# A change to a kernel

A Trainium2 kernel in raw Bass. Each change is traced through the code before it is run; then its result is given, and at the end why.

## The inputs

From the reference program:

~~~python
kernel_name = 'mk_sandwich_d1_jaxref_r8_8b87e7'
~~~

The reference program's inputs, by name, type and shape:

~~~text
L0_attn_hidden_states: float32 [2, 512, 512]
L0_attn_Wq_a: float32 [512, 192]
L0_attn_q_a_ln_w: float32 [192]
L0_attn_Wq_b: float32 [192, 6144]
L0_attn_Wkv_a: float32 [512, 128]
L0_attn_kv_a_ln_w: float32 [64]
L0_attn_Wkv_b: float32 [64, 8192]
L0_attn_Wo: float32 [4096, 512]
L0_ffn_w1q: float32 [1376, 128]
L0_ffn_a1: float32 [2, 512]
L0_ffn_b1: float32 [1376, 2]
L0_ffn_w3q: float32 [1376, 128]
L0_ffn_a3: float32 [2, 512]
L0_ffn_b3: float32 [1376, 2]
L0_ffn_w2q: float32 [512, 344]
L0_ffn_a2: float32 [2, 1376]
L0_ffn_b2: float32 [512, 2]
~~~

## The kernel

This version passes the check below. Parts that the changes do not touch are left out, as marked.

~~~python
import concourse.bass as bass
from concourse import mybir
import numpy as np
F32 = mybir.dt.float32
F32R = mybir.dt.float32r
ALU = mybir.AluOpType
ACT = mybir.ActivationFunctionType
AX = mybir.AxisListType
P = 128
BATCH, SEQ, D = 2, 512, 512
TOK = BATCH * SEQ
TB = TOK // P
QB = SEQ // P
DC = D // P
H, PAIRS = 32, 16
RQ, RKV = 192, 64
NOPE, ROPE, VD = 128, 64, 128
HR = ROPE // 2
LAT = RQ + RKV + ROPE
SCALE = float(NOPE + ROPE) ** -0.5
LN_EPS, RMS_EPS = 1e-5, 1e-6
BIG = 3.0e38
XB = 5
TQ = (4, XB)
UNITS = 2 * QB
PU = BATCH * UNITS
HID, RANK = 1376, 2
FOLD = 4
W2C = HID // FOLD
RT = (W2C + P - 1) // P
RROWS = [min(P, W2C - P * r) for r in range(RT)]
SQ_COLS = 2 * 2 * P + 2 * RKV + 2 * 2 * ROPE
SV_COLS = 2 * RKV + 2 * D
LORA_SCALE = 0.5
CST_BYTES = 4 * (3 * SEQ + 8)
# ... lines 36 to 40 left out
    def take(self, name, shape, dt=F32):
        t = self.nc.alloc_sbuf_tensor_at(name, shape, dt, offset=self.at)
        self.at += (4 * int(np.prod(shape[1:])) + 31) // 32 * 32
        assert self.at <= self.end, (name, self.at, self.end)
        return t
def build(nc, x_d, wa_d, lnw_d, cst_d, kcs_d, sq_d, sv_d, w13_d, bs_d, a13_d, a2_d, w2_d, b2_d, out_d):
    wvo_d = nc.dram_tensor("wvo_scratch", [PAIRS, P, D], F32, kind="Internal").ap()
# ... lines 48 to 50 left out
    ident = keep.take("ident", [P, P])
    keep_eps = keep.take("eps", [P, 8])
    cst = keep.take("cst", [P, 3 * SEQ + 8])
# ... lines 54 to 104 left out
    x1 = pro.take("x1", [P, TB, D])
    xn2 = pro.take("xn2", [P, D])
    fold = pro.take("fold", [P, P])
    xn2t = pro.take("xn2t", [P, DC, P])
    xft = pro.take("xft", [P, TOK])
# ... lines 110 to 116 left out
    ffn = Map(nc, start + 4 * P + 32 + CST_BYTES, late)
# ... lines 118 to 121 left out
    xf_lo = ffn.take("xf_lo", [P, TOK], F32R)
    b2 = ffn.take("b2", [P, D])
    a2 = ffn.take("a2", [P, RT, FOLD, 32])
    l2 = ffn.take("l2", [P, 2, SEQ])
    sg = ffn.take("sg", [P, 2, SEQ])
    ff2 = Map(nc, top - 4 * 2 * PAIRS * D, top)
    gu = ff2.take("gu", [P, 8, SEQ])
    fs = ff2.take("fs", [P, 2, RT, SEQ])
    fs_hi = ff2.take("fs_hi", [P, 2, RT, SEQ], F32R)
    fs_lo = ff2.take("fs_lo", [P, 2, RT, SEQ], F32R)
    ff3 = Map(nc, late, late + 28 * 1024)
    wd = ff3.take("wd", [P, RT, D])
    wd_hi = ff3.take("wd_hi", [P, RT, D], F32R)
    wd_lo = ff3.take("wd_lo", [P, RT, D], F32R)
    z2 = ff3.take("z2", [P, 2, D])
    yo = ff3.take("yo", [P, 2, D])
    st3 = ff3.take("st3", [P, 2, 16])
    bank = [nc.alloc_psum_tensor(f"bank{i}", [P, 512], F32) for i in range(8)]
    def sems(phase, words):
        return Semaphores((n, nc.alloc_semaphore(f"{phase}_{n}")) for n in words.split())
    f = sems("first", """eps_set table_set stats_made_raw ident_zero ident_made wa_in lnw_in cst_in kcs_in stats_made std_made rstd_made xn_made
        x_turned xt_hi_made xt_split wa_hi_made wa_split lat_made squares_summed std_rms_made rstd_rms_made
        qn_made krot_parts kvn_made qk_turned qk_hi_made qk_split""")
    x_in = [nc.alloc_semaphore(f"x_in{t}") for t in range(TB)]
    a = sems("attention", """sq_in sv_in wq_made wq_hi_made wq_split q_made q_rotated pe_added qt_hi_made qt_split
        s_made s_masked exp_made p_turned p_moved o_made rinv_made rb_made r_made r_moved o_scaled
        wvo_made wvo_moved wvo_out""")
    c = sems("projection", """rstd2_made xn2_made wv_in0 wv_in1 wv_in2 wv_hi_made wv_split o_hi_made o_split o_used y_made x1_in w13_in bs_in a13_in
        dve_step act_step std1_made z_made std2_made fold_made y_turned xt2_moved xf_moved lp_made lp_hi_made lp_split""")
    g = sems("forward", """wd_in b2_in a2_in w_hi_made w_split xf_hi_made xf_split bs_hi_made bs_split bs_fixed wd_hi_made wd_split
        gate_made up_made silu_made gu_made la_made fold_added fs_hi_made fs_split l2_made
        y_made std_made z_made dve_step out_made out_sent""")
    xb = x_d.rearrange("b (t p) d -> (b t) p d", p=P)
    ob = out_d.rearrange("b (t p) d -> (b t) p d", p=P)
    block = nc.Block()
    with block:
        @block.sync
        def _(sp):
            sp.dma_start(xa[:, 0, :], xb[0]).then_inc(x_in[0], 16)
            sp.dma_start(wa[:, :, :], wa_d).then_inc(f.wa_in, 16)
            for t in range(1, 4):
                sp.dma_start(xa[:, t, :], xb[t]).then_inc(x_in[t], 16)
            sp.dma_start(lnw[:, :], lnw_d).then_inc(f.lnw_in, 16)
            sp.dma_start(kcs[:, :, :, :], kcs_d).then_inc(f.kcs_in, 16)
            sp.dma_start(sq[:, :], sq_d[0]).then_inc(a.sq_in, 16)
            for t in range(4, TB):
                sp.dma_start(xa[:, t, :], xb[t]).then_inc(x_in[t], 16)
            sp.dma_start(cst[:, :], cst_d).then_inc(f.cst_in, 16)
            sp.dma_start(sv[:, :], sv_d[0]).then_inc(a.sv_in, 16)
            with nc.sync.Fori(0, PAIRS - 1) as p:
                sp.wait_ge(a.wq_split, p + 1)
                sp.dma_start(sq[:, :], sq_d[bass.ds(p + 1, 1)].rearrange("a p n -> p (a n)")).then_inc(a.sq_in, 16)
                sp.wait_ge(a.wvo_made, p + 1)
                sp.dma_start(sv[:, :], sv_d[bass.ds(p + 1, 1)].rearrange("a p n -> p (a n)")).then_inc(a.sv_in, 16)
                sp.wait_ge(a.wvo_moved, p + 1)
                sp.dma_start(wvo_d[bass.ds(p, 1)].rearrange("a p n -> p (a n)"), vs[:, :]).then_inc(a.wvo_out, 16)
            sp.wait_ge(a.q_made, 4 * PAIRS)
            for k in range(PAIRS // 2):
                if k == 3:
                    sp.wait_ge(a.wvo_moved, PAIRS)
                    sp.dma_start(wvo_d[PAIRS - 1], vs[:, :]).then_inc(a.wvo_out, 16)
                if k >= 3:
                    sp.wait_ge(c.wv_split, k - 2)
                if k == PAIRS // 2 - 1:
                    sp.wait_ge(a.wvo_out, 16 * PAIRS)
                sp.dma_start(wv_raw[:, k % 3, :, :], wvo_d[2 * k:2 * k + 2].rearrange("a p n -> p a n"))\
                  .then_inc((c.wv_in0, c.wv_in1, c.wv_in2)[k % 3], 16)
            sp.wait_ge(a.o_scaled, 2 * PAIRS)
            sp.dma_start(x1[:, :, :], xb.rearrange("t p d -> p t d")).then_inc(c.x1_in, 16)
            sp.dma_start(w13[:, :, :], w13_d).then_inc(c.w13_in, 16)
            sp.dma_start(a13[:, :, :], a13_d).then_inc(c.a13_in, 16)
            sp.dma_start(bs[:, :], bs_d).then_inc(c.bs_in, 16)
            sp.wait_ge(c.o_used, 2 * TB)
            sp.dma_start(a2[:, :, :, :], a2_d).then_inc(g.a2_in, 16)
            sp.dma_start(wd[:, :, :], w2_d).then_inc(g.wd_in, 16)
            sp.dma_start(b2[:, :], b2_d).then_inc(g.b2_in, 16)
            for t in range(TB):
                sp.wait_ge(g.out_made, t + 1)
                sp.dma_start(ob[t], yo[:, t % 2, :]).then_inc(g.out_sent, 16)
                if t + 1 < TB:
                    sp.wait_ge(g.out_sent, 16 * (t + 1))
            sp.wait_ge(g.out_sent, 16 * TB)
        @block.gpsimd
        def _(pool):
            nc.gpsimd.memset(ident[:, :], 0.0).then_inc(f.ident_zero, 1)
            pool.wait_ge(f.ident_zero, 1)
            nc.gpsimd.affine_select(out=ident[:, :], in_=ident[:, :], compare_op=ALU.not_equal, fill=1.0,
                                    base=0, pattern=[[-1, P]], channel_multiplier=1).then_inc(f.ident_made, 1)
            for k in range(DC):
                pool.wait_ge(f.wa_hi_made, k + 1)
                nc.gpsimd.tensor_tensor(wa_lo[:, k, :], wa[:, k, :], wa_hi[:, k, :].bitcast(F32), ALU.subtract)\
                  .then_inc(f.wa_split, 1)
            def add_rotated(gi, h, spread_before=None):
                if spread_before is not None:
                    pool.wait_ge(a.rb_made, spread_before)
# ... lines 217 to 228 left out
            def body(p, first=False, last=False):
                for h in range(2):
                    add_rotated(4 * p + 2 + h, h, 2 * p if h == 0 and not first else None)
                spread(2 * p, 4 * p + 4, first)
                if not last:
                    for h in range(2):
                        add_rotated(4 * p + 4 + h, h, 2 * p + 1 if h == 0 else None)
                spread(2 * p + 1, 4 * p + (4 if last else 6))
# ... lines 237 to 253 left out
        def _(act):
# ... lines 255 to 293 left out
            def split_weights(k):
                act.wait_ge((c.wv_in0, c.wv_in1, c.wv_in2)[k % 3], 16 * (k // 3 + 1))
                for q in (2 * k, 2 * k + 1):
                    last = nc.scalar.activation(wv[:, PAIRS - 1 - q, 0, :], wv_raw[:, k % 3, q % 2, :], ACT.Copy)
                last.then_inc(c.wv_hi_made, 1)
            def split_output(t, hh):
                if t:
                    act.wait_ge(c.o_used, 2 * t + hh - 1)
                if hh:
                    act.wait_ge(a.o_scaled, 2 * PAIRS - (1 if t < QB else 0))
                nc.scalar.activation(o_s[:, hh, 0, :, :], ot[:, t, 8 * hh:8 * hh + 8, :], ACT.Copy)\
                  .then_inc(c.o_hi_made, 1)
            def lora_hi(u):
                act.wait_ge(c.lp_made, u + 1)
                nc.scalar.activation(lg[0:96, u * P:(u + 1) * P], bank[4][0:96, 0:P], ACT.Copy,
                                     scale=cst[0:96, 3 * SEQ:3 * SEQ + 1])
                nc.scalar.activation(lu[0:96, u * P:(u + 1) * P], bank[4][0:96, 0:P], ACT.Copy,
                                     scale=cst[0:96, 3 * SEQ + 1:3 * SEQ + 2]).then_inc(c.lp_hi_made, 1)
            def body(p, first=False, last=False):
                for k in range(PU):
                    if last and k in (9, 10, 11):
                        split_weights(k - 9)
                    if last and k == 13:
                        split_output(0, 0)
                    move_p(PU * p + k, k, 2 * p - 1 + k // UNITS if k % UNITS == 0 and not first else None)
                    n = k + 2
                    if n < PU:
                        exponent(PU * p + n, n, first and n < 4, 2 * p if n == UNITS and not first else None)
                    elif not last:
                        exponent(PU * p + n, n - PU, False, 2 * p + 1 if n == PU else None)
                    if k == 1 and not last:
                        weights_hi(p + 1)
                    if k in (2, 4):
                        h = (k - 2) // 2
                        query_hi(4 * p + 2 + h, 1, h, None if first else PU * (p - 1) + UNITS + QB * (h + 1))
                    if k in (10, 12) and not last:
                        h = (k - 10) // 2
                        query_hi(4 * p + 4 + h, 0, h, PU * p + QB * (h + 1))
                    if k == 5 and not first:
                        move_r(2 * p - 1)
                    if k == 12:
                        move_r(2 * p, first)
                    if k == 9:
                        act.wait_ge(a.wvo_made, p + 1)
                        if not first:
                            act.wait_ge(a.wvo_out, 16 * p)
                        nc.scalar.activation(vs[:, :], bank[XB][:, :], ACT.Copy).then_inc(a.wvo_moved, 1)
# ... lines 341 to 346 left out
            for t in range(TB + 4):
# ... lines 348 to 372 left out
                if t == 0:
                    act.wait_ge(f.wa_in, 16)
                    for k in range(DC):
                        nc.scalar.activation(wa_hi[:, k, :], wa[:, k, :], ACT.Copy).then_inc(f.wa_hi_made, 1)
                if t + 1 < TB:
                    deviation(t + 1)
# ... lines 379 to 385 left out
            with nc.scalar.Fori(1, PAIRS - 1) as p:
                body(p)
            body(PAIRS - 1, last=True)
            act.wait_ge(a.o_made, 2 * PAIRS)
            split_weights(3)
            move_r(2 * PAIRS - 1)
            for k in range(4, PAIRS // 2):
                if k == PAIRS // 2 - 1:
                    act.wait_ge(a.o_scaled, 2 * PAIRS)
                split_weights(k)
            for t in range(TB + 2):
                if t < TB:
                    split_output(t, 1)
                if 0 <= t - 2:
                    u = t - 2
                    act.wait_ge(c.y_turned, u + 1)
                    if u:
                        act.wait_ge(c.lp_made, u)
                    nc.scalar.activation(xn2t[:, :, :], bank[2][:, :].rearrange("p (c n) -> p c n", c=DC), ACT.Copy)
                    nc.scalar.activation(xft[:, u * P:(u + 1) * P], bank[3][:, 0:P], ACT.Copy).then_inc(c.xt2_moved, 1)
                if 0 <= t - 1 < TB:
                    u = t - 1
                    act.wait_ge(c.dve_step, 7 * u + 2)
                    nc.scalar.activation(st2[:, 8:9], st2[:, 7:8], ACT.Sqrt, bias=eps_ln).then_inc(c.std1_made, 1)
                    act.wait_ge(c.dve_step, 7 * u + 4)
                    if u:
                        act.wait_ge(c.y_turned, u)
                    nc.scalar.activation(xn2[:, :], bank[u % 2][:, :], ACT.Identity, scale=st2[:, 9:10],
                                         bias=st2[:, 10:11]).then_inc(c.z_made, 1)
                    act.wait_ge(c.dve_step, 7 * u + 7)
                    nc.scalar.activation(st2[:, 8:9], st2[:, 7:8], ACT.Sqrt, bias=eps_ln).then_inc(c.std2_made, 1)
                if t + 1 < TB:
                    split_output(t + 1, 0)
                if 0 <= t - 3 < TB - 2:
                    lora_hi(t - 3)
                if t == 4:
                    act.wait_ge(c.o_used, 6)
                    act.wait_ge(c.o_split, 6)
                    act.wait_ge(c.w13_in, 16)
                if t in (4, 5):
                    nc.scalar.activation(w13_hi[:, t - 4, :], w13[:, t - 4, :], ACT.Copy).then_inc(g.w_hi_made, 1)
                if t == 6:
                    act.wait_ge(c.o_split, 10)
                    act.wait_ge(c.bs_in, 16)
                    nc.scalar.activation(bs_s[:, :], bs[:, :], ACT.Copy).then_inc(g.bs_hi_made, 1)
                    nc.scalar.activation(xf_hi[:, 0:SEQ], xft[:, 0:SEQ], ACT.Copy).then_inc(g.xf_hi_made, 1)
            lora_hi(TB - 2)
            def down_hi(hf, r):
                n = RROWS[r]
                act.wait_ge(g.fold_added, 3 * (3 * hf + r + 1))
                nc.scalar.activation(fs_hi[0:n, hf, r, :], fs[0:n, hf, r, :], ACT.Copy).then_inc(g.fs_hi_made, 1)
            for hf in range(2):
                for n in range(12):
                    G, rows = 12 * hf + n, RROWS[n // FOLD]
                    act.wait_ge(g.gate_made, G + 1)
                    if G >= 2:
                        act.wait_ge(g.gu_made, G - 1)
                    nc.scalar.activation(sg[0:rows, G % 2, :], bank[5 + G % 2][0:rows, :], ACT.Silu)\
                      .then_inc(g.silu_made, 1)
                    if G == 1:
                        lora_hi(TB - 1)
                        nc.scalar.activation(xf_hi[:, SEQ:TOK], xft[:, SEQ:TOK], ACT.Copy).then_inc(g.xf_hi_made, 1)
                    if G == 5:
                        act.wait_ge(g.wd_in, 16)
                        nc.scalar.activation(wd_hi[:, :, :], wd[:, :, :], ACT.Copy).then_inc(g.wd_hi_made, 1)
                    if n in (7, 11):
                        down_hi(hf, n // FOLD - 1)
                down_hi(hf, RT - 1)
                act.wait_ge(g.la_made, RT * (hf + 1))
                nc.scalar.activation(l2[:, hf, :], bank[3][:, :], ACT.Copy, scale=LORA_SCALE).then_inc(g.l2_made, 1)
            for t in range(TB):
                act.wait_ge(g.dve_step, 5 * t + 2)
                nc.scalar.activation(st3[:, t % 2, 8:9], st3[:, t % 2, 7:8], ACT.Sqrt, bias=eps_ln)\
                  .then_inc(g.std_made, 1)
                act.wait_ge(g.dve_step, 5 * t + 4)
                nc.scalar.activation(z2[:, t % 2, :], bank[t % 2][:, :], ACT.Identity, scale=st3[:, t % 2, 9:10],
                                     bias=st3[:, t % 2, 10:11]).then_inc(g.z_made, 1)
        @block.vector
        def _(dve):
# ... lines 465 to 473 left out
            def rotate_swapped(gi, h, first=False):
# ... lines 475 to 477 left out
                G = bank[6 + h]
# ... lines 479 to 508 left out
            def split_weights(k):
                dve.wait_ge(c.wv_hi_made, k + 1)
                for q in (2 * k, 2 * k + 1):
                    last = nc.vector.tensor_tensor(wv[:, PAIRS - 1 - q, 1, :], wv_raw[:, k % 3, q % 2, :],
                                                   wv[:, PAIRS - 1 - q, 0, :].bitcast(F32), ALU.subtract)
                last.then_inc(c.wv_split, 1)
            def split_output(t, hh):
                dve.wait_ge(c.o_hi_made, 2 * t + hh + 1)
                nc.vector.tensor_tensor(o_s[:, hh, 1, :, :], ot[:, t, 8 * hh:8 * hh + 8, :],
                                        o_s[:, hh, 0, :, :].bitcast(F32), ALU.subtract).then_inc(c.o_split, 1)
            def lora_lo(u):
                dve.wait_ge(c.lp_hi_made, u + 1)
                for k, l in enumerate((lg, lu)):
                    last = nc.vector.scalar_tensor_tensor(l[64:96, u * P:(u + 1) * P], bank[4][64:96, 0:P],
                                                          cst[64:96, 3 * SEQ + k:3 * SEQ + k + 1],
                                                          l[64:96, u * P:(u + 1) * P].bitcast(F32),
                                                          ALU.mult, ALU.subtract)
                last.then_inc(c.lp_split, 1)
            def body(p, first=False, last=False):
                for k in range(PU):
                    if last and k in (10, 11, 12):
                        split_weights(k - 10)
                    if last and k == 14:
                        split_output(0, 0)
                    n = k + 2
                    if n < PU or not last:
                        mask_and_max(PU * p + n, n % PU)
                    if k == 2 and not last:
                        weights_lo(p + 1)
                    b, r, gi = (1, k, 4 * p + 2) if k < UNITS else (0, k - UNITS, 4 * p + 4)
                    if k < UNITS or not last:
                        if r == 1:
                            rotate_swapped(gi + 1, 1)
                        if r in (0, 2):
                            rotate_own(gi + r // 2, r // 2)
                        if r in (3, 5):
                            query_lo(gi + r // 2 - 1, b, r // 2 - 1)
                        if r == 7 and not last:
                            rotate_swapped(gi + 2, 0)
                    if k == 6 and not first:
                        scale_o(2 * p - 1, p - 1, 1)
                    if k == 13:
                        scale_o(2 * p, p, 0)
                    if k == 7:
                        invert(2 * p, 0, first)
                    if k == 15:
                        invert(2 * p + 1, 1)
# ... lines 556 to 625 left out
            with nc.vector.Fori(1, PAIRS - 1) as p:
                body(p)
            body(PAIRS - 1, last=True)
            split_weights(3)
            scale_o(2 * PAIRS - 1, PAIRS - 1, 1)
            steps = [0]
            def step(ins, sem):
                steps[0] += 1
                ins.then_inc(sem, 1)
                dve.wait_ge(sem, steps[0])
            def statistics(st, src, sem):
                step(nc.vector.bn_stats(st[:, 0:6], src), sem)
                step(nc.vector.bn_aggr(st[:, 6:8], st[:, 0:6]), sem)
            for k in range(4, PAIRS // 2):
                split_weights(k)
            for t in range(TB + 2):
                if 0 <= t - 1 < TB:
                    dve.wait_ge(c.y_made, t)
                    statistics(st2, bank[(t - 1) % 2][:, :], c.dve_step)
                if t < TB:
                    split_output(t, 1)
                if 0 <= t - 1 < TB:
                    u = t - 1
                    dve.wait_ge(c.std1_made, u + 1)
                    step(nc.vector.reciprocal(st2[:, 9:10], st2[:, 8:9]), c.dve_step)
                    step(nc.vector.tensor_scalar(st2[:, 10:11], st2[:, 6:7], st2[:, 9:10], -1.0, ALU.mult, ALU.mult),
                         c.dve_step)
                    dve.wait_ge(c.z_made, u + 1)
                    if u == 0:
                        dve.wait_ge(c.x1_in, 16)
                    step(nc.vector.tensor_tensor(x1[:, u, :], x1[:, u, :], xn2[:, :], ALU.add), c.dve_step)
                    statistics(st2, x1[:, u, :], c.dve_step)
                    dve.wait_ge(c.std2_made, u + 1)
                    nc.vector.reciprocal(st2[:, 11:12], st2[:, 8:9]).then_inc(c.rstd2_made, 1)
                    dve.wait_ge(c.rstd2_made, u + 1)
                    nc.vector.tensor_scalar(xn2[:, :], x1[:, u, :], st2[:, 6:7], st2[:, 11:12],
                                            ALU.subtract, ALU.mult).then_inc(c.xn2_made, 1)
                    dve.wait_ge(c.xn2_made, u + 1)
                    if u:
                        dve.wait_ge(c.y_turned, u)
                    nc.vector.tensor_reduce(fold[:, :], xn2[:, :].rearrange("p (c n) -> p n c", c=DC), AX.X, ALU.add)\
                      .then_inc(c.fold_made, 1)
                if t + 1 < TB:
                    split_output(t + 1, 0)
                if 0 <= t - 3 < TB - 2:
                    lora_lo(t - 3)
                if t in (4, 5):
                    dve.wait_ge(g.w_hi_made, t - 3)
                    nc.vector.tensor_tensor(w13_lo[:, t - 4, :], w13[:, t - 4, :], w13_hi[:, t - 4, :].bitcast(F32),
                                            ALU.subtract).then_inc(g.w_split, 1)
                if t == 6:
                    dve.wait_ge(g.bs_hi_made, 1)
# ... lines 678 to 682 left out
            lora_lo(TB - 2)
            def down_lo(hf, r):
                n = RROWS[r]
                dve.wait_ge(g.fs_hi_made, 3 * hf + r + 1)
                nc.vector.tensor_tensor(fs_lo[0:n, hf, r, :], fs[0:n, hf, r, :], fs_hi[0:n, hf, r, :].bitcast(F32),
                                        ALU.subtract).then_inc(g.fs_split, 1)
            for hf in range(2):
                for n in range(12):
                    G, rows = 12 * hf + n, RROWS[n // FOLD]
                    dve.wait_ge(g.silu_made, G + 1)
                    dve.wait_ge(g.up_made, G + 1)
                    if G >= 8:
                        dve.wait_ge(g.la_made, G // 4 - 1)
                        dve.wait_ge(g.fold_added, 3 * (G // 4 - 1))
                    nc.vector.tensor_tensor(gu[0:rows, G % 8, :], bank[(7, 2)[G % 2]][0:rows, :], sg[0:rows, G % 2, :],
                                            ALU.mult).then_inc(g.gu_made, 1)
                    if G == 2:
                        lora_lo(TB - 1)
                        dve.wait_ge(g.xf_hi_made, 2)
                        nc.vector.tensor_tensor(xf_lo[:, SEQ:TOK], xft[:, SEQ:TOK], xf_hi[:, SEQ:TOK].bitcast(F32),
                                                ALU.subtract).then_inc(g.xf_split, 1)
                    if G == 6:
                        dve.wait_ge(g.wd_hi_made, 1)
                        nc.vector.tensor_tensor(wd_lo[:, :, :], wd[:, :, :], wd_hi[:, :, :].bitcast(F32), ALU.subtract)\
                          .then_inc(g.wd_split, 1)
                    if n in (8,):
                        down_lo(hf, 0)
                down_lo(hf, 1)
                down_lo(hf, 2)
            steps[0] = 0
            for t in range(TB):
                st = st3[:, t % 2, :]
                dve.wait_ge(g.y_made, t + 1)
                statistics(st, bank[t % 2][:, :], g.dve_step)
                dve.wait_ge(g.std_made, t + 1)
                step(nc.vector.reciprocal(st[:, 9:10], st[:, 8:9]), g.dve_step)
                step(nc.vector.tensor_scalar(st[:, 10:11], st[:, 6:7], st[:, 9:10], -1.0, ALU.mult, ALU.mult), g.dve_step)
                dve.wait_ge(g.z_made, t + 1)
                if t >= 2:
                    dve.wait_ge(g.out_sent, 16 * (t - 1))
                nc.vector.tensor_tensor(yo[:, t % 2, :], x1[:, t, :], z2[:, t % 2, :], ALU.add).then_inc(g.out_made, 1)
                step(nc.vector.memset(st[:, 15:16], 0.0), g.dve_step)
        @block.tensor
        def _(pe):
            def three(out, w_hi, w_lo, x_hi, x_lo, start, stop):
                nc.tensor.matmul(out, w_hi, x_hi, start=start, stop=False)
                nc.tensor.matmul(out, w_hi, x_lo, start=False, stop=False)
                return nc.tensor.matmul(out, w_lo, x_hi, start=False, stop=stop)
            def absorb_query(w):
# ... lines 732 to 737 left out
                last.then_inc(a.wq_made, 1)
            def query(gi, b, h, w=None, first=False):
                if w is not None:
                    pe.wait_ge(a.wq_split, w + 1)
# ... lines 742 to 776 left out
            def turn_r(m):
                pe.wait_ge(a.rb_made, m + 1)
                for i in range(QB):
                    last = nc.tensor.transpose(bank[XB][:, i * P:(i + 1) * P], rb[:, i, :, :].rearrange("p h n -> p (h n)"),
                                               ident[:, :])
                last.then_inc(a.r_made, 1)
# ... lines 783 to 877 left out
            def project(t, hh):
                pe.wait_ge(c.o_split, 2 * t + hh + 1)
                if t >= 2 and hh == 0:
                    pe.wait_ge(c.z_made, t - 1)
                for k in range(PAIRS // 2):
                    q = 8 * hh + k
                    if t == 0 and k % 2 == 0:
                        pe.wait_ge(c.wv_split, q // 2 + 1)
                    last = three(bank[t % 2][:, :], o_s[:, hh, 0, k, :], o_s[:, hh, 1, k, :],
                                 wv[:, PAIRS - 1 - q, 0, :], wv[:, PAIRS - 1 - q, 1, :], q == 0, q == PAIRS - 1)
                last.then_inc(c.o_used, 1)
                if hh:
                    pe.wait_ge(c.o_used, 2 * t + 2)
                    pe.sem_inc(c.y_made, 1)
            def turn_y(u):
                pe.wait_ge(c.fold_made, u + 1)
                if u:
                    pe.wait_ge(c.xt2_moved, u)
                for k in range(DC):
                    nc.tensor.transpose(bank[2][:, k * P:(k + 1) * P], xn2[:, k * P:(k + 1) * P], ident[:, :])
                nc.tensor.transpose(bank[3][:, 0:P], fold[:, :], ident[:, :]).then_inc(c.y_turned, 1)
            def lora_latents(u):
                pe.wait_ge(c.xt2_moved, u + 1)
                if u:
                    pe.wait_ge(c.lp_split, u)
                else:
                    pe.wait_ge(c.a13_in, 16)
                for k in range(DC):
                    last = nc.tensor.matmul(bank[4][0:96, 0:P], a13[:, k, :], xn2t[:, k, :], start=(k == 0), stop=(k == DC - 1))
                last.then_inc(c.lp_made, 1)
            pe.wait_ge(a.s_masked, PU * PAIRS)
            project(0, 0)
            pe.wait_ge(a.r_moved, 2 * PAIRS - 1)
            turn_r(2 * PAIRS - 1)
            project(0, 1)
            for t in range(1, TB):
                project(t, 0)
# ... lines 915 to 925 left out
            def lora_down(hf, r):
                G, rows = 12 * hf + 4 * r, RROWS[r]
                pe.wait_ge(g.a2_in, 16)
                pe.wait_ge(g.gu_made, G + 4)
                if hf and r == 0:
                    pe.wait_ge(g.l2_made, 1)
                for k in range(FOLD):
                    last = nc.tensor.matmul(bank[3][32 * k:32 * k + 32, :], a2[0:rows, r, k, :], gu[0:rows, (G + k) % 8, :],
                                            start=(r == 0), stop=(r == RT - 1), tile_position=(0, 32 * k),
                                            skip_group_check=True)
                last.then_inc(g.la_made, 1)
            pe.wait_ge(g.xf_split, 1)
            pe.wait_ge(g.bs_split, 1)
            pe.wait_ge(c.lp_split, QB)
            for hf in range(2):
                for n in range(12):
                    G = 12 * hf + n
                    if G < 1:
                        pe.wait_ge(g.w_split, 2)
                        lora_latents(TB - 2)
                    if G == 1:
                        turn_y(TB - 1)
                        lora_latents(TB - 1)
                    if G == 12:
                        pe.wait_ge(g.xf_split, 2)
                        pe.wait_ge(c.lp_split, TB)
                    if G >= 2:
                        pe.wait_ge(g.silu_made, G - 1)
                    gate_or_up(0, G, n, hf).then_inc(g.gate_made, 1)
                    if G >= 2:
                        pe.wait_ge(g.gu_made, G - 1)
                    gate_or_up(1, G, n, hf).then_inc(g.up_made, 1)
                    if n in (5, 9):
                        lora_down(hf, n // FOLD - 1)
                lora_down(hf, RT - 1)
            pe.wait_ge(g.wd_split, 1)
            pe.wait_ge(g.b2_in, 16)
            for t in range(TB):
                hf, q = t // QB, t % QB * P
                pe.wait_ge(g.fs_split, 3 * (hf + 1))
                pe.wait_ge(g.l2_made, hf + 1)
                if t >= 2:
                    pe.wait_ge(g.z_made, t - 1)
                for r in range(RT):
                    n = RROWS[r]
                    three(bank[t % 2][:, :], fs_hi[0:n, hf, r, q:q + P], fs_lo[0:n, hf, r, q:q + P], wd_hi[0:n, r, :],
                          wd_lo[0:n, r, :], r == 0, False)
                nc.tensor.matmul(bank[t % 2][:, :], l2[:, hf, q:q + P], b2[:, :], start=False, stop=True)\
                  .then_inc(g.y_made, 1)
def kernel(**inputs):
    import concourse.bacc as bacc
    from concourse.bass_utils import run_bass_kernel_spmd
    I = {k.removeprefix("L0_"): np.asarray(v) for k, v in inputs.items()}
    x = I["attn_hidden_states"]
    f32 = np.float32
    evens_odds = np.r_[0:ROPE:2, 1:ROPE:2]
    def put(shape, *parts):
        a = np.zeros(shape, f32)
        for at, v in parts:
            a[at] = v
        return a
# ... lines 987 to 992 left out
    cst = np.zeros((P, 3 * SEQ + 8), f32)
# ... lines 994 to 998 left out
    for g in range(3):
        cst[32 * g:32 * g + 2, 3 * SEQ] = LORA_SCALE
        cst[32 * g + 2:32 * g + 4, 3 * SEQ + 1] = LORA_SCALE
    kcs = np.concatenate([cos, cos, -sin, sin], 1).reshape(QB, P, 2, ROPE).transpose(1, 0, 2, 3)
    wq = I["attn_Wq_b"].reshape(RQ, H, NOPE + ROPE)
    wkv = I["attn_Wkv_b"].reshape(RKV, H, NOPE + VD)
    qT = wq[:, :, :NOPE].transpose(1, 2, 0)
# ... lines 1006 to 1017 left out
                              I[n].reshape(RANK, DC, P).transpose(2, 1, 0))
                             for g in range(3) for k, n in enumerate(("ffn_a1", "ffn_a3"))])
    a2r = I["ffn_a2"].reshape(RANK, FOLD, W2C)
    a2 = put((P, RT, FOLD, 32), *[((slice(0, RROWS[r]), r, slice(None), slice(0, RANK)),
                                   a2r[:, :, r * P:r * P + RROWS[r]].transpose(2, 1, 0)) for r in range(RT)])
    w2 = put((P, RT, D), *[((slice(0, RROWS[r]), r), I["ffn_w2q"].T[r * P:r * P + RROWS[r]]) for r in range(RT)])
    b2 = put((P, D), *[(slice(32 * k, 32 * k + RANK), I["ffn_b2"].T) for k in range(FOLD)])
    nc = bacc.Bacc("TRN2", target_bir_lowering=False, num_devices=1)
    arrays = dict(x=x, wa=wa, lnw=lnw, cst=cst, kcs=kcs, sq=sq, sv=sv, w13=w13, bs=bs, a13=a13, a2=a2, w2=w2, b2=b2)
    arrays = {k: np.ascontiguousarray(v) for k, v in arrays.items()}
    args = [nc.dram_tensor(k, v.shape, F32, kind="ExternalInput").ap() for k, v in arrays.items()]
    out = nc.dram_tensor("out", x.shape, F32, kind="ExternalOutput").ap()
# ... lines 1030 to 1033 left out
~~~

## The check

Each version is built for the chip and then run in the instruction-level simulator with its race detector on. The run must end, and the outputs must be finite and agree with the reference within bounds. A version can fail by a data race, a semaphore race, a deadlock, NaN or inf, wrong values, a read of memory that it has not written, or a refusal by the build. The simulator fills memory that was never written with NaN and refuses most reads of bytes that still belong to an earlier tile.

## Change 1, to the kernel above

~~~diff
--- before.py
+++ after.py
@@ -21,6 +21,7 @@
 LN_EPS, RMS_EPS = 1e-5, 1e-6
 BIG = 3.0e38
 XB = 5
+YB = (0, 1, 4)
 TQ = (4, XB)
 UNITS = 2 * QB
 PU = BATCH * UNITS
@@ -122,7 +123,8 @@
     xf_lo = ffn.take("xf_lo", [P, TOK], F32R)
     b2 = ffn.take("b2", [P, D])
     a2 = ffn.take("a2", [P, RT, FOLD, 32])
-    l2 = ffn.take("l2", [P, 2, SEQ])
+    b2_s = ffn.take("b2_s", [P, D], F32R)
+    l2 = ffn.take("l2", [P, 2, SEQ], F32R)
     sg = ffn.take("sg", [P, 2, SEQ])
     ff2 = Map(nc, top - 4 * 2 * PAIRS * D, top)
     gu = ff2.take("gu", [P, 8, SEQ])
@@ -137,6 +139,8 @@
     yo = ff3.take("yo", [P, 2, D])
     st3 = ff3.take("st3", [P, 2, 16])
     bank = [nc.alloc_psum_tensor(f"bank{i}", [P, 512], F32) for i in range(8)]
+    def turned(u):
+        return 2 if u < TB - 1 else 0
     def sems(phase, words):
         return Semaphores((n, nc.alloc_semaphore(f"{phase}_{n}")) for n in words.split())
     f = sems("first", """eps_set table_set stats_made_raw ident_zero ident_made wa_in lnw_in cst_in kcs_in stats_made std_made rstd_made xn_made
@@ -146,11 +150,12 @@
     a = sems("attention", """sq_in sv_in wq_made wq_hi_made wq_split q_made q_rotated pe_added qt_hi_made qt_split
         s_made s_masked exp_made p_turned p_moved o_made rinv_made rb_made r_made r_moved o_scaled
         wvo_made wvo_moved wvo_out""")
-    c = sems("projection", """rstd2_made xn2_made wv_in0 wv_in1 wv_in2 wv_hi_made wv_split o_hi_made o_split o_used y_made x1_in w13_in bs_in a13_in
+    c = sems("projection", """rstd2_made xn2_made wv_in0 wv_in1 wv_in2 wv_hi_made wv_split o_hi_made o_split o_used x1_in w13_in bs_in a13_in
         dve_step act_step std1_made z_made std2_made fold_made y_turned xt2_moved xf_moved lp_made lp_hi_made lp_split""")
     g = sems("forward", """wd_in b2_in a2_in w_hi_made w_split xf_hi_made xf_split bs_hi_made bs_split bs_fixed wd_hi_made wd_split
-        gate_made up_made silu_made gu_made la_made fold_added fs_hi_made fs_split l2_made
-        y_made std_made z_made dve_step out_made out_sent""")
+        gate_made up_made silu_made gu_made la_made fold_added fs_hi_made fs_split l2_hi_made l2_split
+        b2_hi_made b2_lo_made b2_split y_made moments_raw moments_made std_made rstd_made shift_made z_made out_made
+        out_sent0 out_sent1""")
     xb = x_d.rearrange("b (t p) d -> (b t) p d", p=P)
     ob = out_d.rearrange("b (t p) d -> (b t) p d", p=P)
     block = nc.Block()
@@ -197,10 +202,9 @@
             sp.dma_start(b2[:, :], b2_d).then_inc(g.b2_in, 16)
             for t in range(TB):
                 sp.wait_ge(g.out_made, t + 1)
-                sp.dma_start(ob[t], yo[:, t % 2, :]).then_inc(g.out_sent, 16)
-                if t + 1 < TB:
-                    sp.wait_ge(g.out_sent, 16 * (t + 1))
-            sp.wait_ge(g.out_sent, 16 * TB)
+                sp.dma_start(ob[t], yo[:, t % 2, :]).then_inc((g.out_sent0, g.out_sent1)[t % 2], 16)
+            for sent in (g.out_sent0, g.out_sent1):
+                sp.wait_ge(sent, 16 * (TB // 2))
         @block.gpsimd
         def _(pool):
             nc.gpsimd.memset(ident[:, :], 0.0).then_inc(f.ident_zero, 1)
@@ -309,6 +313,12 @@
                                      scale=cst[0:96, 3 * SEQ:3 * SEQ + 1])
                 nc.scalar.activation(lu[0:96, u * P:(u + 1) * P], bank[4][0:96, 0:P], ACT.Copy,
                                      scale=cst[0:96, 3 * SEQ + 1:3 * SEQ + 2]).then_inc(c.lp_hi_made, 1)
+            def move_turned(u):
+                act.wait_ge(c.y_turned, u + 1)
+                if u:
+                    act.wait_ge(c.lp_made, u)
+                nc.scalar.activation(xn2t[:, :, :], bank[turned(u)][:, :].rearrange("p (c n) -> p c n", c=DC), ACT.Copy)
+                nc.scalar.activation(xft[:, u * P:(u + 1) * P], bank[3][:, 0:P], ACT.Copy).then_inc(c.xt2_moved, 1)
             def body(p, first=False, last=False):
                 for k in range(PU):
                     if last and k in (9, 10, 11):
@@ -386,6 +396,7 @@
             with nc.scalar.Fori(1, PAIRS - 1) as p:
                 body(p)
             body(PAIRS - 1, last=True)
+            split_output(0, 1)
             act.wait_ge(a.o_made, 2 * PAIRS)
             split_weights(3)
             move_r(2 * PAIRS - 1)
@@ -393,16 +404,14 @@
                 if k == PAIRS // 2 - 1:
                     act.wait_ge(a.o_scaled, 2 * PAIRS)
                 split_weights(k)
-            for t in range(TB + 2):
-                if t < TB:
+            for t in range(TB + 1):
+                if 0 < t < TB:
                     split_output(t, 1)
-                if 0 <= t - 2:
+                if 0 <= t - 3 < TB - 2:
+                    lora_hi(t - 3)
+                if 0 <= t - 2 < TB - 1:
                     u = t - 2
-                    act.wait_ge(c.y_turned, u + 1)
-                    if u:
-                        act.wait_ge(c.lp_made, u)
-                    nc.scalar.activation(xn2t[:, :, :], bank[2][:, :].rearrange("p (c n) -> p c n", c=DC), ACT.Copy)
-                    nc.scalar.activation(xft[:, u * P:(u + 1) * P], bank[3][:, 0:P], ACT.Copy).then_inc(c.xt2_moved, 1)
+                    move_turned(u)
                 if 0 <= t - 1 < TB:
                     u = t - 1
                     act.wait_ge(c.dve_step, 7 * u + 2)
@@ -416,8 +425,6 @@
                     nc.scalar.activation(st2[:, 8:9], st2[:, 7:8], ACT.Sqrt, bias=eps_ln).then_inc(c.std2_made, 1)
                 if t + 1 < TB:
                     split_output(t + 1, 0)
-                if 0 <= t - 3 < TB - 2:
-                    lora_hi(t - 3)
                 if t == 4:
                     act.wait_ge(c.o_used, 6)
                     act.wait_ge(c.o_split, 6)
@@ -434,6 +441,9 @@
                 n = RROWS[r]
                 act.wait_ge(g.fold_added, 3 * (3 * hf + r + 1))
                 nc.scalar.activation(fs_hi[0:n, hf, r, :], fs[0:n, hf, r, :], ACT.Copy).then_inc(g.fs_hi_made, 1)
+            def lora_down_hi(hf):
+                act.wait_ge(g.la_made, RT * (hf + 1))
+                nc.scalar.activation(l2[:, hf, :], bank[3][:, :], ACT.Copy, scale=LORA_SCALE).then_inc(g.l2_hi_made, 1)
             for hf in range(2):
                 for n in range(12):
                     G, rows = 12 * hf + n, RROWS[n // FOLD]
@@ -442,7 +452,9 @@
                         act.wait_ge(g.gu_made, G - 1)
                     nc.scalar.activation(sg[0:rows, G % 2, :], bank[5 + G % 2][0:rows, :], ACT.Silu)\
                       .then_inc(g.silu_made, 1)
-                    if G == 1:
+                    if G == 2:
+                        move_turned(TB - 1)
+                    if G == 3:
                         lora_hi(TB - 1)
                         nc.scalar.activation(xf_hi[:, SEQ:TOK], xft[:, SEQ:TOK], ACT.Copy).then_inc(g.xf_hi_made, 1)
                     if G == 5:
@@ -450,15 +462,21 @@
                         nc.scalar.activation(wd_hi[:, :, :], wd[:, :, :], ACT.Copy).then_inc(g.wd_hi_made, 1)
                     if n in (7, 11):
                         down_hi(hf, n // FOLD - 1)
-                down_hi(hf, RT - 1)
-                act.wait_ge(g.la_made, RT * (hf + 1))
-                nc.scalar.activation(l2[:, hf, :], bank[3][:, :], ACT.Copy, scale=LORA_SCALE).then_inc(g.l2_made, 1)
+                    if G == 13:
+                        down_hi(0, RT - 1)
+                    if G == 14:
+                        lora_down_hi(0)
+                    if G == 7:
+                        act.wait_ge(g.b2_in, 16)
+                        nc.scalar.activation(b2_s[:, :], b2[:, :], ACT.Copy).then_inc(g.b2_hi_made, 1)
+            down_hi(1, RT - 1)
+            lora_down_hi(1)
             for t in range(TB):
-                act.wait_ge(g.dve_step, 5 * t + 2)
+                act.wait_ge(g.moments_made, t + 1)
                 nc.scalar.activation(st3[:, t % 2, 8:9], st3[:, t % 2, 7:8], ACT.Sqrt, bias=eps_ln)\
                   .then_inc(g.std_made, 1)
-                act.wait_ge(g.dve_step, 5 * t + 4)
-                nc.scalar.activation(z2[:, t % 2, :], bank[t % 2][:, :], ACT.Identity, scale=st3[:, t % 2, 9:10],
+                act.wait_ge(g.shift_made, t + 1)
+                nc.scalar.activation(z2[:, t % 2, :], bank[YB[t % 3]][:, :], ACT.Identity, scale=st3[:, t % 2, 9:10],
                                      bias=st3[:, t % 2, 10:11]).then_inc(g.z_made, 1)
         @block.vector
         def _(dve):
@@ -626,6 +644,7 @@
             with nc.vector.Fori(1, PAIRS - 1) as p:
                 body(p)
             body(PAIRS - 1, last=True)
+            split_output(0, 1)
             split_weights(3)
             scale_o(2 * PAIRS - 1, PAIRS - 1, 1)
             steps = [0]
@@ -638,12 +657,14 @@
                 step(nc.vector.bn_aggr(st[:, 6:8], st[:, 0:6]), sem)
             for k in range(4, PAIRS // 2):
                 split_weights(k)
-            for t in range(TB + 2):
+            for t in range(TB + 1):
                 if 0 <= t - 1 < TB:
-                    dve.wait_ge(c.y_made, t)
+                    dve.wait_ge(c.o_used, 2 * t)
                     statistics(st2, bank[(t - 1) % 2][:, :], c.dve_step)
-                if t < TB:
+                if 0 < t < TB:
                     split_output(t, 1)
+                if 0 <= t - 3 < TB - 2:
+                    lora_lo(t - 3)
                 if 0 <= t - 1 < TB:
                     u = t - 1
                     dve.wait_ge(c.std1_made, u + 1)
@@ -667,8 +688,6 @@
                       .then_inc(c.fold_made, 1)
                 if t + 1 < TB:
                     split_output(t + 1, 0)
-                if 0 <= t - 3 < TB - 2:
-                    lora_lo(t - 3)
                 if t in (4, 5):
                     dve.wait_ge(g.w_hi_made, t - 3)
                     nc.vector.tensor_tensor(w13_lo[:, t - 4, :], w13[:, t - 4, :], w13_hi[:, t - 4, :].bitcast(F32),
@@ -686,6 +705,10 @@
                 dve.wait_ge(g.fs_hi_made, 3 * hf + r + 1)
                 nc.vector.tensor_tensor(fs_lo[0:n, hf, r, :], fs[0:n, hf, r, :], fs_hi[0:n, hf, r, :].bitcast(F32),
                                         ALU.subtract).then_inc(g.fs_split, 1)
+            def lora_down_lo(hf):
+                dve.wait_ge(g.l2_hi_made, hf + 1)
+                nc.vector.scalar_tensor_tensor(l2[:, hf, :], bank[3][:, :], cst[:, 3 * SEQ + 2:3 * SEQ + 3],
+                                               l2[:, hf, :].bitcast(F32), ALU.mult, ALU.subtract).then_inc(g.l2_split, 1)
             for hf in range(2):
                 for n in range(12):
                     G, rows = 12 * hf + n, RROWS[n // FOLD]
@@ -696,7 +719,7 @@
                         dve.wait_ge(g.fold_added, 3 * (G // 4 - 1))
                     nc.vector.tensor_tensor(gu[0:rows, G % 8, :], bank[(7, 2)[G % 2]][0:rows, :], sg[0:rows, G % 2, :],
                                             ALU.mult).then_inc(g.gu_made, 1)
-                    if G == 2:
+                    if G == 3:
                         lora_lo(TB - 1)
                         dve.wait_ge(g.xf_hi_made, 2)
                         nc.vector.tensor_tensor(xf_lo[:, SEQ:TOK], xft[:, SEQ:TOK], xf_hi[:, SEQ:TOK].bitcast(F32),
@@ -705,23 +728,44 @@
                         dve.wait_ge(g.wd_hi_made, 1)
                         nc.vector.tensor_tensor(wd_lo[:, :, :], wd[:, :, :], wd_hi[:, :, :].bitcast(F32), ALU.subtract)\
                           .then_inc(g.wd_split, 1)
-                    if n in (8,):
+                    if G == 8:
+                        dve.wait_ge(g.b2_hi_made, 1)
+                        nc.vector.scalar_tensor_tensor(b2[:, :], b2[:, :], cst[:, 3 * SEQ + 3:3 * SEQ + 4],
+                                                       b2_s[:, :].bitcast(F32), ALU.mult, ALU.subtract)\
+                          .then_inc(g.b2_lo_made, 1)
+                        dve.wait_ge(g.b2_lo_made, 1)
+                        nc.vector.tensor_scalar(b2_s[:, :], b2[:, :], cst[:, 3 * SEQ + 4:3 * SEQ + 5], None, ALU.mult)\
+                          .then_inc(g.b2_split, 1)
+                    if n == 8:
                         down_lo(hf, 0)
-                down_lo(hf, 1)
-                down_lo(hf, 2)
-            steps[0] = 0
-            for t in range(TB):
-                st = st3[:, t % 2, :]
-                dve.wait_ge(g.y_made, t + 1)
-                statistics(st, bank[t % 2][:, :], g.dve_step)
-                dve.wait_ge(g.std_made, t + 1)
-                step(nc.vector.reciprocal(st[:, 9:10], st[:, 8:9]), g.dve_step)
-                step(nc.vector.tensor_scalar(st[:, 10:11], st[:, 6:7], st[:, 9:10], -1.0, ALU.mult, ALU.mult), g.dve_step)
-                dve.wait_ge(g.z_made, t + 1)
-                if t >= 2:
-                    dve.wait_ge(g.out_sent, 16 * (t - 1))
-                nc.vector.tensor_tensor(yo[:, t % 2, :], x1[:, t, :], z2[:, t % 2, :], ALU.add).then_inc(g.out_made, 1)
-                step(nc.vector.memset(st[:, 15:16], 0.0), g.dve_step)
+                    if G == 13:
+                        down_lo(0, 1)
+                    if G == 14:
+                        down_lo(0, 2)
+                    if G == 15:
+                        lora_down_lo(0)
+            down_lo(1, 1)
+            down_lo(1, 2)
+            lora_down_lo(1)
+            for t in range(TB + 1):
+                if t < TB:
+                    st = st3[:, t % 2, :]
+                    dve.wait_ge(g.y_made, t + 1)
+                    nc.vector.bn_stats(st[:, 0:6], bank[YB[t % 3]][:, :]).then_inc(g.moments_raw, 1)
+                    dve.wait_ge(g.moments_raw, t + 1)
+                    nc.vector.bn_aggr(st[:, 6:8], st[:, 0:6]).then_inc(g.moments_made, 1)
+                if t:
+                    u = t - 1
+                    dve.wait_ge(g.z_made, u + 1)
+                    if u >= 2:
+                        dve.wait_ge((g.out_sent0, g.out_sent1)[u % 2], 16 * (u // 2))
+                    nc.vector.tensor_tensor(yo[:, u % 2, :], x1[:, u, :], z2[:, u % 2, :], ALU.add).then_inc(g.out_made, 1)
+                if t < TB:
+                    dve.wait_ge(g.std_made, t + 1)
+                    nc.vector.reciprocal(st[:, 9:10], st[:, 8:9]).then_inc(g.rstd_made, 1)
+                    dve.wait_ge(g.rstd_made, t + 1)
+                    nc.vector.tensor_scalar(st[:, 10:11], st[:, 6:7], st[:, 9:10], -1.0, ALU.mult, ALU.mult)\
+                      .then_inc(g.shift_made, 1)
         @block.tensor
         def _(pe):
             def three(out, w_hi, w_lo, x_hi, x_lo, start, stop):
@@ -886,15 +930,12 @@
                     last = three(bank[t % 2][:, :], o_s[:, hh, 0, k, :], o_s[:, hh, 1, k, :],
                                  wv[:, PAIRS - 1 - q, 0, :], wv[:, PAIRS - 1 - q, 1, :], q == 0, q == PAIRS - 1)
                 last.then_inc(c.o_used, 1)
-                if hh:
-                    pe.wait_ge(c.o_used, 2 * t + 2)
-                    pe.sem_inc(c.y_made, 1)
             def turn_y(u):
                 pe.wait_ge(c.fold_made, u + 1)
                 if u:
                     pe.wait_ge(c.xt2_moved, u)
                 for k in range(DC):
-                    nc.tensor.transpose(bank[2][:, k * P:(k + 1) * P], xn2[:, k * P:(k + 1) * P], ident[:, :])
+                    nc.tensor.transpose(bank[turned(u)][:, k * P:(k + 1) * P], xn2[:, k * P:(k + 1) * P], ident[:, :])
                 nc.tensor.transpose(bank[3][:, 0:P], fold[:, :], ident[:, :]).then_inc(c.y_turned, 1)
             def lora_latents(u):
                 pe.wait_ge(c.xt2_moved, u + 1)
@@ -905,10 +946,10 @@
                 for k in range(DC):
                     last = nc.tensor.matmul(bank[4][0:96, 0:P], a13[:, k, :], xn2t[:, k, :], start=(k == 0), stop=(k == DC - 1))
                 last.then_inc(c.lp_made, 1)
+            pe.wait_ge(a.r_moved, 2 * PAIRS - 1)
+            turn_r(2 * PAIRS - 1)
             pe.wait_ge(a.s_masked, PU * PAIRS)
             project(0, 0)
-            pe.wait_ge(a.r_moved, 2 * PAIRS - 1)
-            turn_r(2 * PAIRS - 1)
             project(0, 1)
             for t in range(1, TB):
                 project(t, 0)
@@ -928,7 +969,7 @@
                 pe.wait_ge(g.a2_in, 16)
                 pe.wait_ge(g.gu_made, G + 4)
                 if hf and r == 0:
-                    pe.wait_ge(g.l2_made, 1)
+                    pe.wait_ge(g.l2_split, 1)
                 for k in range(FOLD):
                     last = nc.tensor.matmul(bank[3][32 * k:32 * k + 32, :], a2[0:rows, r, k, :], gu[0:rows, (G + k) % 8, :],
                                             start=(r == 0), stop=(r == RT - 1), tile_position=(0, 32 * k),
@@ -943,9 +984,6 @@
                     if G < 1:
                         pe.wait_ge(g.w_split, 2)
                         lora_latents(TB - 2)
-                    if G == 1:
-                        turn_y(TB - 1)
-                        lora_latents(TB - 1)
                     if G == 12:
                         pe.wait_ge(g.xf_split, 2)
                         pe.wait_ge(c.lp_split, TB)
@@ -955,22 +993,29 @@
                     if G >= 2:
                         pe.wait_ge(g.gu_made, G - 1)
                     gate_or_up(1, G, n, hf).then_inc(g.up_made, 1)
+                    if G == 2:
+                        turn_y(TB - 1)
+                    if G == 3:
+                        lora_latents(TB - 1)
                     if n in (5, 9):
                         lora_down(hf, n // FOLD - 1)
-                lora_down(hf, RT - 1)
+                    if G == 13:
+                        lora_down(0, RT - 1)
             pe.wait_ge(g.wd_split, 1)
-            pe.wait_ge(g.b2_in, 16)
+            pe.wait_ge(g.b2_split, 1)
             for t in range(TB):
+                if t == 1:
+                    lora_down(1, RT - 1)
                 hf, q = t // QB, t % QB * P
                 pe.wait_ge(g.fs_split, 3 * (hf + 1))
-                pe.wait_ge(g.l2_made, hf + 1)
-                if t >= 2:
-                    pe.wait_ge(g.z_made, t - 1)
+                pe.wait_ge(g.l2_split, hf + 1)
+                if t >= 3:
+                    pe.wait_ge(g.z_made, t - 2)
                 for r in range(RT):
                     n = RROWS[r]
-                    three(bank[t % 2][:, :], fs_hi[0:n, hf, r, q:q + P], fs_lo[0:n, hf, r, q:q + P], wd_hi[0:n, r, :],
+                    three(bank[YB[t % 3]][:, :], fs_hi[0:n, hf, r, q:q + P], fs_lo[0:n, hf, r, q:q + P], wd_hi[0:n, r, :],
                           wd_lo[0:n, r, :], r == 0, False)
-                nc.tensor.matmul(bank[t % 2][:, :], l2[:, hf, q:q + P], b2[:, :], start=False, stop=True)\
+                nc.tensor.matmul(bank[YB[t % 3]][:, :], l2[:, hf, q:q + P], b2_s[:, :], start=False, stop=True)\
                   .then_inc(g.y_made, 1)
 def kernel(**inputs):
     import concourse.bacc as bacc
@@ -999,6 +1044,10 @@
     for g in range(3):
         cst[32 * g:32 * g + 2, 3 * SEQ] = LORA_SCALE
         cst[32 * g + 2:32 * g + 4, 3 * SEQ + 1] = LORA_SCALE
+    for k in range(FOLD):
+        cst[32 * k + RANK:32 * k + 2 * RANK, 3 * SEQ + 2] = LORA_SCALE
+        cst[32 * k + 2 * RANK:32 * k + 3 * RANK, 3 * SEQ + 3] = 1
+        cst[32 * k:32 * k + 3 * RANK, 3 * SEQ + 4] = [1] * RANK + [-1] * 2 * RANK
     kcs = np.concatenate([cos, cos, -sin, sin], 1).reshape(QB, P, 2, ROPE).transpose(1, 0, 2, 3)
     wq = I["attn_Wq_b"].reshape(RQ, H, NOPE + ROPE)
     wkv = I["attn_Wkv_b"].reshape(RKV, H, NOPE + VD)
@@ -1018,10 +1067,12 @@
                               I[n].reshape(RANK, DC, P).transpose(2, 1, 0))
                              for g in range(3) for k, n in enumerate(("ffn_a1", "ffn_a3"))])
     a2r = I["ffn_a2"].reshape(RANK, FOLD, W2C)
-    a2 = put((P, RT, FOLD, 32), *[((slice(0, RROWS[r]), r, slice(None), slice(0, RANK)),
-                                   a2r[:, :, r * P:r * P + RROWS[r]].transpose(2, 1, 0)) for r in range(RT)])
+    a2 = put((P, RT, FOLD, 32), *[((slice(0, RROWS[r]), r, slice(None), slice(g * RANK, (g + 1) * RANK)),
+                                   a2r[:, :, r * P:r * P + RROWS[r]].transpose(2, 1, 0)) for r in range(RT)
+                                  for g in range(3)])
     w2 = put((P, RT, D), *[((slice(0, RROWS[r]), r), I["ffn_w2q"].T[r * P:r * P + RROWS[r]]) for r in range(RT)])
-    b2 = put((P, D), *[(slice(32 * k, 32 * k + RANK), I["ffn_b2"].T) for k in range(FOLD)])
+    b2 = put((P, D), *[(slice(32 * k + g * RANK, 32 * k + (g + 1) * RANK), I["ffn_b2"].T)
+                       for k in range(FOLD) for g in range(3)])
     nc = bacc.Bacc("TRN2", target_bir_lowering=False, num_devices=1)
     arrays = dict(x=x, wa=wa, lnw=lnw, cst=cst, kcs=kcs, sq=sq, sv=sv, w13=w13, bs=bs, a13=a13, a2=a2, w2=w2, b2=b2)
     arrays = {k: np.ascontiguousarray(v) for k, v in arrays.items()}
~~~

### Trace

1. Hunks in order.
   - `YB` rotates banks 0, 1, 4 in the final loop.
   - `b2_s` ([P, D] F32R, 2048 bytes per partition) enters the `ffn` map, and `l2` becomes F32R.
   - `turned(u)` gives bank 2, or bank 0 for u=7.
   - Semaphores: `c.y_made`, `g.dve_step`, `g.l2_made` and `g.out_sent` go; `l2_hi_made`, `l2_split`, three `b2_*`, moments, rstd, shift and `out_sent0/1` arrive.
   - SP alternates the output semaphores.
   - ACT: `move_turned`, early `split_output(0, 1)`, `lora_hi` earlier in the trip, `down_hi`/`lora_down_hi` delayed into G=13/14, `b2_s` at G=7.
   - DVE: the matching moves, `lora_down_lo`, the b2 split, a new final loop.
   - PE: `turn_r` earlier, `turn_y(7)` at G=2, `lora_latents(7)` at G=3, `lora_down(0,2)` at G=13, `lora_down(1,2)` at final t=1.
   - Host: three row groups in `a2`/`b2`, three new `cst` columns.

2. Does the signed LoRA split give the right number? ACT writes hi(0.5·la) to all rows. DVE forms `bank[3]*col2 - l2`: rows 0-1 give -hi, rows 2-3 (col2 = 0.5) give lo, rows 4-5 give -hi. For b2, `b2*col3 - b2_s` gives -hi, -hi, lo; multiplying by col4 = 1, -1, -1 gives -hi, hi, -lo. The products are hi·hi, lo·hi and hi·lo. `a2` repeats the two columns at 0:2, 2:4, 4:6 and `b2` repeats the rows, so the values are right. Other rows are zero on both sides. The column list has 6 entries for 6 rows. Columns 2 to 4 fit the 8 spare ones; lines 994 to 998 are left out.

3. Ordering of the b2 split. ACT waits `b2_in`, writes `b2_s`, increments `b2_hi_made`. DVE waits for it, rewrites `b2`, waits `b2_lo_made`, rewrites `b2_s`, increments `b2_split`; PE waits that. Each reader is closed. All operands are SBUF and the final matmul has F32R on both sides. `lora_down_lo` has one tensor input in PSUM, the form `lora_lo` already has.

4. Is bank 0 free for `turn_y(7)`? It last held project(6); DVE statistics and ACT's Identity read it before `fold_made` 7, and PE waits `fold_made` 8. The up product at G=1 writes bank 2, whose last reader is move_turned(6); `lora_latents(6)` at G=0 waits `xt2_moved` 7. Bank 3 is read by move_turned(7), and `lora_latents(7)` waits `xt2_moved` 8 before `lora_down` at n=5. Closed.

5. Can G=2 and 3 deadlock? PE G=2 issues gate, up, turn_y(7). ACT G=2 does silu, then waits `y_turned` 8 and `lp_made` 7, the latter from G=0. PE G=3 needs silu 2 and gu 2, then `lora_latents(7)` waits `xt2_moved` 8 and `lp_split` 7; `lora_lo(6)` precedes the DVE G loop. ACT G=3 waits `lp_made` 8, DVE G=3 waits `lp_hi_made` 8. PE G=12 waits `lp_split` 8. Every edge points back.

6. The projection loop now ends at t=8. ACT `lora_hi(5)` at t=8 waits `lp_made` 6, as move_turned(6) does right after. In a middle trip t=4, `lora_hi(1)` waits `lp_made` 2 and move_turned(2) waits the same 2, so moving it earlier adds no demand. DVE `lora_lo` depends only on that. `y_made` is replaced by `dve.wait_ge(c.o_used, 2 * t)`: 2 for t=1, 16 for t=8, the completed second halves. The semaphore is incremented by the last matmul itself, as the Trainium skill's PSUM page requires. PE lines 915 to 925 are left out and unchanged.

7. Delayed half 0. PE G=13 does `lora_down(0,2)`, giving `la_made` 3; it needs `gu_made` 12. ACT G=13 waits `fold_added` 9, G=14 waits `la_made` 3. DVE G=13 and 14 wait `fs_hi_made` 2 and 3, G=15 waits `l2_hi_made` 1. DVE G=16 reuses slots 0-3 after `la_made` 3 and `fold_added` 9. PE at G=17 overwrites bank 3 after `l2_split` 1. At G=20 DVE wants `la_made` 4, which came at G=17. The pool code behind `fold_added` is left out.

8. Half 1 tail. PE t=0 needs `fs_split` 3 and `l2_split` 1, closes its group in bank 0, then runs `lora_down(1,2)` after `gu_made` 24. ACT and DVE finish `l2` half 1 without needing y. PE t=3 waits `z_made` 1, and DVE reaches the statistics after `lora_down_lo(1)`. No cycle. Bank 4 at t=2 is free by `c.lp_split` 8; bank 1's last reader is before `fold_made` 8.

9. Final DVE loop. `st3` slot 0 is rewritten at t=2 by bn_stats; trip t=1 waited `z_made` 1, which covers ACT's reads of shift and scale for t=0. `z2` slot 0 at t=2 is written after `shift_made` 3, an instruction behind the tensor_tensor for u=0 on DVE. VectorE is strict FIFO by the TensorE page. That page gives FIFO, not completion; but trip t=1's later `wait_ge(g.rstd_made, 2)` follows that add, and bn_aggr and other waited operations separate them as well. `last.then_inc` after two DVE writes leans on the same order.

10. Output semaphores. u=2 waits `out_sent0` ≥ 16, u=3 `out_sent1` ≥ 16, u=6 `out_sent0` ≥ 48. SP issues t=2 only after `out_made` 3, so never two DMAs in flight on one semaphore. End values are 64 each. This respects the DMA page's warning on shared semaphores.

11. `turn_r(31)` earlier writes bank 5. Its readers: the `vs` move at k=9 precedes move_r(30) at k=12, covered by `r_moved` 31; DVE's weights_lo(15) at k=2 of body 14 precedes invert(31) at k=15, which feeds `rb_made` 32 through pool. Project(0,0) keeps its `s_masked` wait for bank 0.

12. Early `split_output(0,1)`. Its source is covered: it waits `o_scaled` 31, produced at DVE k=13. DVE waits `o_hi_made` 2. It now writes `o_s[:, 1]` before ACT's `a.o_made` wait. Could those bytes still be attention data? `o_s` is allocated in left-out lines, so this stays unresolved; half 0 was already written inside the body at k=13.

13. Space: 2048 bytes more in `ffn`, with left-out allocations ahead of it; the total cannot be formed. `sg` moves 2048 bytes up, and `take` asserts against `late`.

14. Weighing: no printed line shows a fault. The riskiest new access is the early write of `o_s[:, 1]`, whose source is closed by `act.wait_ge(a.o_scaled, ...)` and whose placement is unseen; next is bank 0 for turn_y(7), closed by `pe.wait_ge(c.fold_made, u + 1)`. The forecast is a pass, with residual risk in layout.

Verdict before the run: it passes the check (chance of passing: 77 in 100).

### Result

The version passed the check.

## Why change 1 passed

A near version failed with a data race:

~~~text
PsumBankConflict: PSUM bank conflict (core 0): PE WRITE(bank2) and the earlier DVE READ(bank2) both use PSUM bank 2, partitions 0-31, and nothing orders them: the earlier instruction is DVE instruction #1150 and engine PE is only synchronized with DVE instructions through #1149.
Prior Instruction I-2070 : DVE TensorTensor wait:S[forward_up_made]>=2 out=[dt.float32@gu_112_set+512:[[4096, 128], [1, 512]]] in=[dt.float32@bank2_set:[[512, 128], [1, 512]], dt.float32@sg_111_set+512:[[1024, 128], [1, 512]]] op=AluOpType.mult  update:S[forward_gu_made]++1
[cut]
~~~

From that version to this one:

~~~diff
--- before.py
+++ after.py
@@ -140,4 +140,6 @@
     st3 = ff3.take("st3", [P, 2, 16])
     bank = [nc.alloc_psum_tensor(f"bank{i}", [P, 512], F32) for i in range(8)]
+    def turned(u):
+        return 2 if u < TB - 1 else 0
     def sems(phase, words):
         return Semaphores((n, nc.alloc_semaphore(f"{phase}_{n}")) for n in words.split())
@@ -316,5 +318,5 @@
                 if u:
                     act.wait_ge(c.lp_made, u)
-                nc.scalar.activation(xn2t[:, :, :], bank[2][:, :].rearrange("p (c n) -> p c n", c=DC), ACT.Copy)
+                nc.scalar.activation(xn2t[:, :, :], bank[turned(u)][:, :].rearrange("p (c n) -> p c n", c=DC), ACT.Copy)
                 nc.scalar.activation(xft[:, u * P:(u + 1) * P], bank[3][:, 0:P], ACT.Copy).then_inc(c.xt2_moved, 1)
             def body(p, first=False, last=False):
@@ -934,5 +936,5 @@
                     pe.wait_ge(c.xt2_moved, u)
                 for k in range(DC):
-                    nc.tensor.transpose(bank[2][:, k * P:(k + 1) * P], xn2[:, k * P:(k + 1) * P], ident[:, :])
+                    nc.tensor.transpose(bank[turned(u)][:, k * P:(k + 1) * P], xn2[:, k * P:(k + 1) * P], ident[:, :])
                 nc.tensor.transpose(bank[3][:, 0:P], fold[:, :], ident[:, :]).then_inc(c.y_turned, 1)
             def lora_latents(u):
~~~

The break point is the last transpose, `turn_y(TB - 1)`, which PE now issues after the up product of G=2. Up products alternate over `bank[(7, 2)[G % 2]]`, so G=1's product sits in bank 2 until DVE multiplies it. At G=2 PE has waited only for `g.gu_made` ≥ 1, which covers G=0.

The near version transposed into `bank[2]` there. Its message names exactly that pair: the DVE `TensorTensor` waiting for `forward_up_made` ≥ 2 (G=1) reads bank2, and PE is synchronized only through the instruction before it.

Here `return 2 if u < TB - 1 else 0` moves that transpose to bank 0, and `move_turned` reads the same bank. Bank 0 last held projection 6. DVE's statistics and ACT's Identity read it before DVE can reach `fold_made` 8, since DVE waits `z_made` 7 on the way; `pe.wait_ge(c.fold_made, u + 1)` therefore closes the write. ACT's read is closed by `xt2_moved` 8, awaited in `lora_latents(7)`, before the final loop reuses bank 0.

The deciding rule is in the message and in the Trainium skill's PSUM page: two engines on one bank and quadrant must be ordered.

On a chip. No chip run of this version is shown, and a pass in the simulator leaves that open.

The trace in hindsight. The forecast was right. Step 4 decided it: it traced bank 0 to its last readers and closed the write with `fold_made` 8. It did not spell out that bank 2 would still hold G=1's up product at that point, with only `gu_made` 1 awaited, so it showed why bank 0 is safe but not why `turned` exists.



Steps 6, 7, 11, 12 and 13 rest partly on left-out lines: the PE projection loop, the pool folding, the path from `invert` to `rb_made`, the placement of `o_s`, and the space total. The pass settles, for the simulator, the doubts of 12 and 13: the early write of `o_s[:, 1]` raised nothing, and the build found room.

To carry over. When a PSUM write is moved into a loop whose banks rotate, compute from the waits already met at that trip which earlier product another engine may still be reading, and check the chosen bank's last readers and next writer.
